# A change to a kernel

A Trainium2 kernel in raw Bass. Each change is traced through the code before it is run; then its result is given, and at the end why.

## The inputs

The reference program's inputs, by name, type and shape:

~~~text
x: float32 [6250, 256]
src: int32 [206250]
dst: int32 [206250]
edge_weight1: float32 [206250, 1]
L0_gnn_Wq: float32 [256, 256]
L0_gnn_bq: float32 [256]
L0_gnn_Wk: float32 [256, 256]
L0_gnn_bk: float32 [256]
L0_gnn_Wv: float32 [256, 256]
L0_gnn_bv: float32 [256]
L0_gnn_Wo: float32 [256, 256]
L0_gnn_bo: float32 [256]
L0_mix_w_qkv: float32 [1536, 256]
L0_mix_w_out: float32 [256, 512]
L0_mix_b_out: float32 [256]
L0_ffn_gate_w: float32 [256, 8]
L0_ffn_gate_b: float32 [8]
L0_ffn_w1: float32 [8, 256, 1024]
L0_ffn_b1: float32 [8, 1024]
L0_ffn_w2: float32 [8, 1024, 256]
L0_ffn_b2: float32 [8, 256]
~~~

## The kernel

This version passes the check below. Parts that the changes do not touch are left out, as marked.

~~~python
import concourse.bass as bass
from concourse import mybir
from contextlib import ExitStack
N = 6250
NT = 49
NP = NT * 128
E = 206250
NB = 1612
NBP = 1664
EP = NBP * 128
D = 256
H = 8
C = 977
CP = 1024
CE = 978
J = 8
RING = 6
ROW = 520
BLK = 64
MB = 72
TW = 5
HR = 258
XW = 514
BATCHES = ((0, 1), (1, 2), (2, 4), (4, 6), (6, 7))
AHEAD = 35
MIX = 16
AUX = 8
CH = 300
QI = 320
WIDE = 50 * QI + 4 * J * ROW
ROW_WAITS = (10, 10, 10, 8)
EPS = 1e-5
BIG = 1e30
class Sem:
    def __init__(self, handle):
        self.h = handle
        self.n = 0
    def inc(self, ins, k=1):
        ins.then_inc(self.h, k)
        self.n += k
        return (self, self.n)
class Waits:
    def __init__(self):
        self.seen = {}
    def __call__(self, eng, *tokens):
        for tok in tokens:
            if tok is None:
                continue
            s, v = tok
            key = (id(eng), id(s))
            if self.seen.get(key, 0) < v:
                eng.wait_ge(s.h, v)
                self.seen[key] = v
def gps_layer_kernel(nc, x, src, dst, wall, ball, wmix, wqm, wout, wo, bo, b_out, gate_w, gate_b, w1, b1, w2, b2, out):
    f32 = mybir.dt.float32
    bf16 = mybir.dt.bfloat16
    f32r = mybir.dt.float32r
    i32 = mybir.dt.int32
    i16 = mybir.dt.int16
    u16 = mybir.dt.uint16
    ALU = mybir.AluOpType
    ACT = mybir.ActivationFunctionType
    AX = mybir.AxisListType
    V, S, T, G, Y = nc.vector, nc.scalar, nc.tensor, nc.gpsimd, nc.sync
    ctx = ExitStack()
    with ctx:
        sems = {}
        def sem(name):
            sems[name] = Sem(ctx.enter_context(nc.semaphore(name)))
            return sems[name]
        A = ctx.enter_context(nc.sbuf_tensor("arena", [128, 53008 - WIDE], f32))
        with nc.sbuf_tensor("halves", [128, WIDE], f32r) as HL:
            pass
        R12 = ctx.enter_context(nc.sbuf_tensor("wide", [128, WIDE], f32))
        top = [0]
        def take(n):
            top[0] += n
            assert top[0] <= 53008 - WIDE, top[0]
            return A[:, top[0] - n:top[0]]
        def r3(ap, b):
            return ap.rearrange("p (a b) -> p a b", b=b)
        def dram(name, shape, dt=f32):
            return nc.dram_tensor(name, shape, dt, kind="Internal").ap()
        ps = [ctx.enter_context(nc.psum_tensor(f"ps{i}", [128, 512], f32)) for i in range(8)]
        kv_d = dram("kv_d", [NP, ROW])
        q_d = dram("q_d", [NP, QI])
        dst_d = dram("dst_d", [NBP, 128], i32)
        src_d = dram("src_d", [NBP, 128], i32)
        xn_d = dram("xn_d", [NP, D])
        base_d = dram("base_d", [NP, D])
        at_d = dram("at_d", [NP, D])
        hb_d = dram("hb_d", [H * CP, HR])
        sv, sa, sp, sg = sem("sv"), sem("sa"), sem("sp"), sem("sg")
        wait = Waits()
        def v(ins):
            return sv.inc(ins)
        def a(ins):
            return sa.inc(ins)
        def g(ins):
            return sg.inc(ins)
        def dma(eng, o, i, s, **kw):
            return s.inc(eng.dma_start(o, i, **kw), 16)
        def product(o, pairs, first=True, last=True):
            for i, (l, r) in enumerate(pairs):
                m = T.matmul(o, l, r, start=(first and i == 0), stop=(last and i == len(pairs) - 1))
            return m
        R0 = take(12544)
        R1 = R12[:, 0:50 * QI]
        R2 = R12[:, 50 * QI:WIDE]
        R3 = take(3848 + TW * (CH + 2) // 2)
        IDX = R12[:, WIDE - 3200:WIDE]
        xnT = R0.rearrange("p (t k n) -> p t k n", k=2, n=128)
        some = A[:, top[0]:top[0] + 264]
        finite = A[:, top[0]:top[0] + 512]
# ... lines 115 to 118 left out
        M = r3(M_flat, 256)
# ... lines 120 to 145 left out
        def temp(n):
            pre[0] += n
            assert pre[0] <= 2048
            return R3[:, pre[0] - n:pre[0]]
# ... lines 150 to 177 left out
        v(V.tensor_scalar(out=ident128, in0=ident, scalar1=128.0, scalar2=None, op0=ALU.mult))
# ... lines 179 to 181 left out
        v(V.tensor_scalar(out=valid, in0=e0, scalar1=float(N - 48 * 128), scalar2=None, op0=ALU.is_lt))
        v(V.tensor_scalar(out=e1, in0=e0, scalar1=1.0, scalar2=None, op0=ALU.is_equal))
        v(V.tensor_copy(pidx, e0))
        v(V.tensor_scalar(out=big49, in0=e0, scalar1=float(NT), scalar2=1000.0, op0=ALU.is_equal, op1=ALU.mult))
# ... lines 186 to 189 left out
        def load_x(grp, q=Y):
            b = grp % 3
            if grp < 6:
                r = x[grp * 896:(grp + 1) * 896, :].rearrange("(t p) d -> p t d", p=128)
                return dma(q, xbuf[b], r, s_x[b])
            r = x[grp * 896:grp * 896 + 768, :].rearrange("(t p) d -> p t d", p=128)
            dma(q, xbuf[b][:, 0:6, :], r, s_x[b])
            return dma(q, xbuf[b][0:N - 48 * 128, 6, :], x[48 * 128:N, :], s_x[b])
        t_x = {0: load_x(0, S)}
        s_w = sem("s_w")
        W = r3(R2[:, 0:1536], 768)
        bal = R2[:, 1536:2304]
        wmx = r3(R2[:, 2304:4352], 1024)
# ... lines 203 to 238 left out
        st = take(42)
        mv = take(14)
        rs, nmr = take(7), temp(7)
        def spread(xt, js):
            for i in js:
                last = v(V.bn_stats(st[:, 6 * i:6 * i + 6], xt[:, i, :]))
            wait(V, last)
            for i in js:
                v(V.bn_aggr(mv[:, 2 * i:2 * i + 2], st[:, 6 * i:6 * i + 6]))
        def inverse_root(o, i, eps=None):
            wait(S, a(S.activation(o, i, ACT.Ln, bias=epsc if eps is None else eps)))
            return a(S.activation(o, o, ACT.Exp, scale=-0.5))
        def root(n):
            wait(S, (sv, sv.n))
            return inverse_root(rs[:, 0:n], r3(mv, 2)[:, 0:n, 1])
        def center(xt, i, o=None):
            wait(V, (sv, sv.n))
            o = xt if o is None else o
            return v(V.tensor_scalar(out=o[:, i, :], in0=xt[:, i, :], scalar1=mv[:, 2 * i:2 * i + 1],
                                     scalar2=rs[:, i:i + 1], op0=ALU.subtract, op1=ALU.mult))
        def norm(xt, n, o=None):
            spread(xt, range(n))
            wait(V, root(n))
            for i in range(n):
                last = center(xt, i, o)
            return last
# ... lines 265 to 321 left out
        QUARTERS = [(0, 13), (13, 26), (26, 39), (39, 50)]
        more = [None]
        t_kv = []
        def pump(n=1):
            for _ in range(n):
                if more[0] is not None and next(more[0], "end") == "end":
                    more[0] = None
        s_rows = [sem(f"s_row{i}") for i in range(4)]
        t_rows = []
        def take_rows(t_blk):
            wait(G, t_blk, t_ed)
            for q, (c0, c1) in enumerate(QUARTERS):
                for c in range(c0, c1):
                    t = s_rows[q].inc(G.indirect_dma_start(out=rows[:, c, :], out_offset=None, in_=dst_d,
                                                           in_offset=bass.IndirectOffsetOnAxis(ap=blki[:, c:c + 1], axis=0)), 16)
                t_rows.append(t)
        def take_own(t_rp):
            wait(G, t_rp, t_src)
            for c in range(NT):
                t_own = s_ix.inc(G.indirect_dma_start(out=own[c // 32][:, c % 32, :], out_offset=None, in_=src_d,
                                                      in_offset=bass.IndirectOffsetOnAxis(ap=rpc[:, c:c + 1], axis=1)), 16)
            return t_own
        def keep_own(t_own):
            wait(Y, t_own)
            ids_of = q_d.rearrange("(p c) d -> p c d", c=NT)
            dma(Y, ids_of[:, 0:32, 256:QI], own[0].bitcast(f32), s_own)
            t_own_.append(dma(Y, ids_of[:, 32:NT, 256:QI], own[1].bitcast(f32), s_own))
        def ranks():
# ... lines 350 to 396 left out
            wait(V, t)
            v(V.tensor_tensor(part_f[:, 0:NT], start_[:, 0:NT], part_f[:, 0:NT], ALU.subtract))
            wait(T, t)
            t_base = sp.inc(T.matmul(ps[7][:, 0:1], tri, start_[:, NT - 1:NT], start=True, stop=True))
            yield
            yield
# ... lines 403 to 418 left out
            for q in range(14):
                if q < 13:
                    b = ps[5 + 2 * (q % 2)]
                    wait(T, read.get(q - 2))
                    for i in range(min(4, NT - 4 * q)):
                        c = 4 * q + i
                        T.matmul(b[:, i * 128:(i + 1) * 128], start_hi[:, c:c + 1].to_broadcast([128, 128]), ident128, start=True, stop=False)
                        T.matmul(b[:, i * 128:(i + 1) * 128], start_lo[:, c:c + 1].to_broadcast([128, 128]), identb, start=False, stop=False)
                        m = T.matmul(b[:, i * 128:(i + 1) * 128], trib, OHc[:, c, :], start=False, stop=True)
                    made[q] = sp.inc(m)
                if q >= 1:
                    u = q - 1
# ... lines 431 to 444 left out
            wait(V, t)
            for c0, c1 in QUARTERS:
                c1 = min(c1, NT)
                t = v(V.tensor_tensor(low[:, c0:c1, :], iota.unsqueeze(1).to_broadcast([128, c1 - c0, 128]),
                                      rest[:, c0:c1].unsqueeze(2).to_broadcast([128, c1 - c0, 128]), ALU.is_equal))
                yield
            found, sorted_ = {}, ps[7]
            def spread_values(q):
                c0, c1 = QUARTERS[q]
                c1 = min(c1, NT)
                n = c1 - c0
                wait(V, (sv, sv.n))
                t = v(V.tensor_tensor(high[:, 0:n, :], iota[:, 0:NT].unsqueeze(1).to_broadcast([128, n, NT]),
                                      part_f[:, c0:c1].unsqueeze(2).to_broadcast([128, n, NT]), ALU.is_equal))
                wait(V, t, found.get(q - 2))
                spread_to[q] = v(V.tensor_tensor(spreadv[q % 2][:, 0:n, :, :], high[:, 0:n, :].unsqueeze(2).to_broadcast([128, n, 3, NT]),
                                                 vals[:, c0:c1, :].unsqueeze(3).to_broadcast([128, n, 3, NT]), ALU.mult))
                yield
            def place(q):
                c0, c1 = QUARTERS[q]
                c1 = min(c1, NT)
                wait(T, spread_to[q])
                for c in range(c0, c1):
                    m = T.matmul(sorted_[:, 0:3 * NT], low[:, c, :], spreadv[q % 2][:, c - c0, :, :].rearrange("p c n -> p (c n)"),
                                 start=(c == 0), stop=(c == NT - 1))
                    if c - c0 == (c1 - c0) // 2:
                        sp.inc(m)
                        yield
                found[q] = sp.inc(m)
            keep_own(t_own)
            spread_to = {}
            for q in range(5):
                if q < 4:
                    yield from spread_values(q)
                if q > 0:
                    yield from place(q - 1)
                    yield
            yield
            yield
            yield from tables(found[3], r3(sorted_[:, 0:3 * NT], NT))
        qi = r3(R1, QI)
        qs = qi[:, :, 0:256]
        own = [r3(R2[:, 4352:6400], BLK).bitcast(i32), r3(R3[:, 2048:2048 + (NT - 32) * BLK], BLK).bitcast(i32)]
        s_ix, s_own, s_q, s_q0 = sem("s_ix"), sem("s_own"), sem("s_q"), sem("s_q0")
        t_own_ = []
        maskT = R3[:, 2048:2048 + (NT + 1) * MB // 2].bitcast(bf16).rearrange("p (t c j) -> p t c j", c=BLK // J, j=J + 1)
        rpc = temp(50).bitcast(i32)
        ind = temp(CH)
        nth = R3[:, 32:32 + CH]
        nrow, last_, few = R3[0:1, 2560:2560 + CH], R3[0:1, 2976:2976 + CH + 4], R3[0:1, 3400:3400 + NT]
        spot = R3[0:1, 2048:2048 + CH]
        tabC = R3[0:1, 3848:3848 + TW * (CH + 2) // 2].bitcast(i16).rearrange("p (c w) -> p c w", w=TW)
        tabF = R3[0:1, 3848:3848 + TW * (CH + 2) // 2].bitcast(u16)
        t_rg = [None]
        def tables(t_tb, digit):
            t = v(V.memset(degS, 0.0))
            v(V.memset(rpS, float(E)))
            fx, fy = sml[0][:, 0:NT], sml[2][:, 0:NT]
            wait(V, t_tb, t, (sv, sv.n))
            v(V.tensor_copy(fx, digit[:, 0, :]))
            v(V.tensor_copy(rpS[:, 0:NT], digit[:, 1, :]))
            v(V.tensor_copy(degS[:, 0:NT], digit[:, 2, :]))
            wait(V, (sv, sv.n))
            t_ds = v(V.tensor_copy(permS[:, 0:NT], fx))
            wait(V, t_h0, *t_own_)
            t_q49 = v(V.memset(qi[:, NT, :], 0.0))
            wait(G, t_q49, t_ds, *t_own_, *t_qs)
            for c in range(NT):
                (s_q0 if c < RING else s_q).inc(G.indirect_dma_start(out=qi[:, c, :], out_offset=None, in_=q_d,
                                                                     in_offset=bass.IndirectOffsetOnAxis(ap=permS[:, c:c + 1], axis=0)), 16)
            yield
            wait(T, t_ds)
            t = sp.inc(T.transpose(ps[5][0:50, 0:128], degS, ident))
            yield
            yield
            wait(V, t)
            mxd = sml[2]
            mtmp = sml[0]
            t = v(V.tensor_reduce(mxd[0:50, 0:1], ps[5][0:50, 0:128], AX.X, ALU.max))
            wait(V, t)
            t = v(V.tensor_scalar(out=mxd[0:50, 1:2], in0=mxd[0:50, 0:1], scalar1=float(J - 1), scalar2=float(J), op0=ALU.add, op1=ALU.max))
            wait(V, t)
            t = v(V.tensor_copy(mxd[0:50, 2:3].bitcast(i32), mxd[0:50, 1:2]))
# ... lines 528 to 536 left out
            T.matmul(ps[5][0:1, 128:178], mxd[0:50, 4:5], ident[0:50, 0:50], start=True, stop=True)
            t = sp.inc(T.matmul(ps[5][0:50, 192:193], tri[0:50, 0:50], mxd[0:50, 5:6], start=True, stop=True))
            t_i = v(V.tensor_copy(nth[:, 0:128], iota))
            for i in range(1, 3):
# ... lines 541 to 549 left out
            t = v(V.tensor_tensor(pe, pf, mxd[0:50, 5:6], ALU.add))
            v(V.scalar_tensor_tensor(out=cf[:, 0:1], in0=pf, scalar=-8.0, in1=mxd[0:50, 6:7], op0=ALU.mult, op1=ALU.subtract))
            v(V.tensor_scalar(out=cf[:, 2:3], in0=pidx[0:50, :], scalar1=-64.0, scalar2=None, op0=ALU.mult))
            v(V.tensor_scalar(out=cf[:, 1:2], in0=pidx[0:50, :], scalar1=-64.0, scalar2=None, op0=ALU.mult))
# ... lines 554 to 558 left out
            v(V.scalar_tensor_tensor(out=cf[:, 1:2], in0=pf, scalar=8.0, in1=cf[:, 1:2], op0=ALU.mult, op1=ALU.add))
            t = v(V.scalar_tensor_tensor(out=ind[0:50, :], in0=nth[0:50, :], scalar=pe, in1=ind[0:50, :], op0=ALU.is_ge, op1=ALU.subtract))
            wait(T, t)
            made_ = []
            for i in range(3):
                made_.append(sp.inc(T.matmul(ps[5 + i][0:1, 0:CH], cf[:, i:i + 1], ind[0:50, :], start=True, stop=True)))
            v(V.tensor_scalar(out=mtmp[0:1, 0:NT], in0=mtmp[0:1, 0:NT], scalar1=0.0, scalar2=None, op0=ALU.max))
            wait(V, (sv, sv.n))
            v(V.tensor_copy(nsl[0:1, 0:NT], mtmp[0:1, 0:NT]))
# ... lines 568 to 572 left out
            wait(T, t)
            made_.append(sp.inc(T.matmul(ps[5][0:1, 0:CH], cf[:, 3:4], ind[0:50, :], start=True, stop=True)))
            wait(V, t, made_[1])
            v(V.memset(last_[:, 0:4], 0.0))
            v(V.tensor_scalar(out=nrow, in0=nrow, scalar1=0.0, scalar2=8.0, op0=ALU.max, op1=ALU.min))
            t = v(V.scalar_tensor_tensor(out=spot, in0=nth[0:1, :], scalar=8.0, in1=ps[6][0:1, 0:CH], op0=ALU.mult, op1=ALU.add))
            wait(V, t)
# ... lines 580 to 604 left out
            t = v(V.tensor_scalar(out=mtmp[0:1, 50:51], in0=mtmp[0:1, 50:51], scalar1=float((MIX + 3 + AUX) * RING - RING - 1),
                                  scalar2=float(RING + 1), op0=ALU.max, op1=ALU.add))
            wait(V, t)
            t = v(V.tensor_scalar(out=mtmp[0:1, 51:52], in0=mtmp[0:1, 50:51], scalar1=65536 // RING + 1.0, scalar2=None, op0=ALU.mult))
            wait(V, t)
            t = v(V.tensor_copy(mtmp[0:1, 52:53].bitcast(i32), mtmp[0:1, 51:52]))
            wait(V, t)
            t_rg[0] = v(V.tensor_scalar(out=nsl[0:1, 62:63], in0=mtmp[0:1, 52:53].bitcast(i32), scalar1=16, scalar2=None, op0=ALU.arith_shift_right))
            yield
            wait(V, t_h0)
            v(V.memset(maskT[:, :, :, J], 0.0))
            t_nch = v(V.tensor_tensor(maskT[:, :, :, 0:J],
                                      r3(iota[:, 0:BLK], J).unsqueeze(1).to_broadcast([128, NT + 1, BLK // J, J]),
                                      degS.unsqueeze(2).unsqueeze(3).to_broadcast([128, NT + 1, BLK // J, J]), ALU.is_ge))
            wait(V, (sv, sv.n))
            t_nch = v(V.memset(maskT[:, :, 0, J], 1.0))
            wait(V, t_nch)
            v(V.tensor_scalar(out=maskT, in0=maskT, scalar1=-BIG, scalar2=None, op0=ALU.mult))
        wait(V, t_w)
        v(V.tensor_scalar(out=W[:, :, 512:768], in0=W[:, :, 512:768], scalar1=32.0 ** -0.5, scalar2=None, op0=ALU.mult))
        t_bl = v(V.tensor_scalar(out=bal[:, 512:768], in0=bal[:, 512:768], scalar1=32.0 ** -0.5, scalar2=None, op0=ALU.mult))
        t_W = t_bl
        wait(V, t_W)
        stage = [R2[:, 9984 + 776 * i:9984 + 776 * (i + 1)] for i in range(3)]
        stv = [st_[:, 256:520].rearrange("p (h e) -> p h e", e=33) for st_ in stage]
        for i in range(3):
            v(V.memset(stv[i][:, :, 32], 1.0))
        s_sq, s_st = [[sem(f"{n}{i}") for i in range(3)] for n in ("s_sq", "s_st")]
        t_qs, t_st = [None] * 3, [None] * 3
        t_q, t_mm, t_ev = {}, {}, {}
        t_xT = {}
        t_tp = {}
        W0 = r3(R0[:, 8320:10368], 1024)
        mean = R3[:, 0:32]
        def mix_mean():
            wait(V, t_w2)
            t = v(V.tensor_reduce(mean, wmx.rearrange("p k (g d) -> p (k g) d", d=64), AX.X, ALU.add))
            wait(V, t)
            return v(V.tensor_scalar(out=mean, in0=mean, scalar1=1.0 / 64, scalar2=None, op0=ALU.mult))
        def center_s(xt, i, t_nm):
            wait(S, t_nm)
            return a(S.activation(xt[:, i, :], xt[:, i, :], ACT.Identity, bias=nmr[:, i:i + 1], scale=rs[:, i:i + 1]))
        def query(u):
            b = ps[u % 4][:, 0:256]
            wait(T, t_xT[u], t_q.get(u - 4), t_W)
            tm = sp.inc(product(b, [(xnT[:, u, k, :], W[:, k, 512:768]) for k in range(2)]))
            wait(V, tm, t_qs[u % 3])
            t_q[u] = v(V.tensor_tensor(stage[u % 3][:, 520:776], b, bal[:, 512:768], ALU.add))
            wait(Y, t_q[u])
            t_qs[u % 3] = dma(Y, q_d[u * 128:(u + 1) * 128, 0:256], stage[u % 3][:, 520:776], s_sq[u % 3])
        def key_value(u):
            wait(T, t_q[max(z for z in range(NT) if z % 4 == u % 4)], t_ev.get(u - 4))
            t_mm[u] = sp.inc(product(ps[u % 4][:, :], [(xnT[:, u, k, :], W[:, k, 0:512]) for k in range(2)]))
        def key_value_out(u):
            b = ps[u % 4]
            wait(V, t_mm[u], t_st[u % 3])
            v(V.tensor_tensor(stage[u % 3][:, 0:256], b[:, 0:256], bal[:, 0:256], ALU.add))
            t_ev[u] = v(V.tensor_tensor(stv[u % 3][:, :, 0:32], r3(b[:, 256:512], 32), r3(bal[:, 256:512], 32), ALU.add))
            wait(Y, t_ev[u])
            t_st[u % 3] = dma(Y, kv_d[u * 128:(u + 1) * 128, :], stage[u % 3][:, 0:ROW], s_st[u % 3])
        s_xn = sem("s_xn")
        t_nm = {}
        s_hz = sem("s_hz")
        wait(Y, t_em)
        t_h0 = dma(Y, hb_d[0:512, :].rearrange("(p j) d -> p (j d)", p=128), blank, s_hz)
        more[0] = ranks()
        for grp in range(7):
            for j in range(7):
                t = grp * 7 + j
                if grp > 0 and j + 2 < 7:
                    t_n[grp, j + 2] = center_s(xbuf[grp % 3], j + 2, t_nm[grp])
                if grp + 1 < 7 and j in (2, 3, 4):
                    wait(V, t_x[grp + 1])
                    spread(xbuf[(grp + 1) % 3], range(0, 2) if j == 2 else range(2, 4) if j == 3 else range(4, 7))
                if grp + 1 < 7 and j == 5:
                    wait(S, t_n[grp, 6])
                    t_sq_ = root(7)
                if grp + 1 < 7 and j == 6:
                    wait(V, t_sq_)
                    t_nm[grp + 1] = v(V.scalar_tensor_tensor(out=nmr, in0=r3(mv, 2)[:, :, 0], scalar=-1.0, in1=rs, op0=ALU.mult, op1=ALU.mult))
                    for i in range(2):
                        t_n[grp + 1, i] = center_s(xbuf[(grp + 1) % 3], i, t_nm[grp + 1])
                pt = ps[(6, 4)[t % 2]]
                wait(T, t_n[grp, j] if grp else t_n[0, 6], t_xT.get(t - 2), t_id)
                for k in range(2):
                    t_tp[t] = sp.inc(T.transpose(pt[:, k * 128:(k + 1) * 128], xbuf[grp % 3][:, j, k * 128:(k + 1) * 128], ident))
                wait(S, t_tp[t])
                t_xT[t] = a(S.activation(xnT[:, t, :, :], r3(pt[:, 0:256], 128), ACT.Copy))
                if t > 0:
                    query(t - 1)
                pump()
            if grp + 3 < 7:
                if grp + 3 == 6:
                    wait(V, t_tp[grp * 7 + 6])
                    wait(Y, v(V.memset(xbuf[0][:, 6, :], 0.0)))
                wait(Y, t_tp[grp * 7 + 6])
                t_x[grp + 3] = load_x(grp + 3)
        query(NT - 1)
        for u in range(NT + 1):
            if u < NT:
                key_value(u)
            if u > 0:
                key_value_out(u - 1)
            if u % 3 == 1 and u // 3 < 7:
                grp = u // 3
                wait(Y, t_xT[grp * 7 + 6])
                dma(Y, xn_d[grp * 896:(grp + 1) * 896, :].rearrange("(t p) d -> p t d", p=128), r3(R0[:, grp * 1792:(grp + 1) * 1792], 256), s_xn)
            pump(2)
            if u == 43:
                t_wm = mix_mean()
                wait(V, (s_xn, s_xn.n), t_wm, t_mm[40])
                V.memset(st[:, 16:17], 64 * EPS)
                t_wm = v(V.tensor_tensor(W0.rearrange("p k (g d) -> p (k g) d", d=64), wmx.rearrange("p k (g d) -> p (k g) d", d=64),
                                         mean.unsqueeze(2).to_broadcast([128, 32, 64]), ALU.subtract))
        while more[0] is not None:
            pump()
        e_fr = sem("e_fr").h
        def grant(n, *tokens):
            wait(T, *tokens)
            for _ in range(n):
                T.nop().then_inc(e_fr, 1)
        grant(RING - 1, t_ev[NT - 1], *t_st, (s_xn, s_xn.n), t_wm)
        kvb = [b.rearrange("p (j n) -> p j n", n=ROW) for b in
               [z[:, i * J * ROW:(i + 1) * J * ROW] for z, i in ((R2, 0), (R0, 0), (R0, 1), (R2, 2), (R2, 3), (R2, 1))]]
        kvv = [b[:, :, 256:ROW].rearrange("p j (h e) -> p j h e", e=33) for b in kvb]
        prod = R3[:, 0:2048]
        slow, kvs, q_row, o_row = prod[:, 0:256], prod[:, 256:256 + ROW], prod[:, 776:776 + QI], prod[:, 1096:1352]
        sp_ = R0[:, 12416:12512]
        mo = [R0[:, 11392:11648], *means]
        aT = r3(R0[:, 11648:11904], 128)
        acc3 = acc.rearrange("p (h e) -> p h e", e=33)
        psE = [ps[0], ps[1], ps[5]]
        xm = [R0[:, 8320 + 512 * i:8576 + 512 * i] for i in range(RING)]
        xr = [R0[:, 8576 + 512 * i:8832 + 512 * i] for i in range(RING)]
        brow = R0[0:1, 11904:12416]
        xw_ = [r3(b, 128) for b in (R0[:, 10368:10624], R0[:, 10624:10880], R1[:, NT * QI:NT * QI + 256])]
        raw = R0[:, 10880:11392]
        wq_s, wou_s = r3(R0[:, 8320:9344], 256), r3(R0[:, 9344:10368], 256)
        T1 = R0[:, 10368:11392]
        dsb = R0[:, 11904:12416]
        kv_sb = [M_flat, dsb]
        k_ps, v_ps = ps[4][:, 0:256], ps[4][:, 256:512]
        ssq, rr_, eps64 = st[:, 0:8], st[:, 8:16], st[:, 16:17]
        xm3 = [r3(b, 128) for b in xm]
        S_ps = S_sb
        S3 = S_ps.rearrange("p (j h) -> p j h", h=8)
        p_ps = ps[3][:, 0:8 * J]
        p3 = p_ps.rearrange("p (j h) -> p j h", h=8)
        D3 = Db.rearrange("p (j h) -> p j h", h=8)
        q_ps = ps[2][:, 0:256]
        qsf = R1
        ixf = R1.bitcast(i32)
        mkf = R3[:, 2048:2048 + (NT + 1) * MB // 2].bitcast(bf16)
        base_ps = [ps[4][:, 0:256], ps[7][:, 0:256]]
        def esem(n):
            return sem("e_" + n).h
        e_arr = [esem(f"arr{i}") for i in range(RING)]
        e_d, e_e, e_pv, e_sc, e_al, e_dm = [esem(n) for n in ("d", "e", "pv", "sc", "al", "dm")]
        e_prod, e_red, e_mask, e_max, e_n0, e_n1, e_n2, e_n3 = [esem(n) for n in
            ("prod", "red", "mask", "max", "n0", "n1", "n2", "n3")]
        e_fin, e_tp, e_at, e_wo, e_ao = [esem(n) for n in ("fin", "tp", "at", "wo", "ao")]
        e_x, e_bs = [[esem(f"{n}{i}") for i in range(RING)] for n in ("x", "bs")]
# ... lines 767 to 774 left out
        XH = R12[:, 0:NT * XW].rearrange("p (t w) -> p t w", w=XW)
        s_x2 = [sem(f"s_x2_{i}") for i in range(7)]
        s_we = [sem("s_we0"), sem("s_we1")]
        w1r, w2r = r3(R0[:, 0:2048], 1024), r3(R0[:, 2048:4096], 256)
        t_x2 = {}
        def place(c):
            return (c + AHEAD) % NT
        def tiles_of(grp):
            return slice(place(7 * grp), place(7 * grp) + 7)
        def attention_in(grp):
            t_x2[grp] = dma(Y, XH[:, tiles_of(grp), 0:256], at_d[grp * 896:grp * 896 + 896, :].rearrange("(t p) d -> p t d", p=128), s_x2[grp])
        def base_in(grp):
            n_, r0, c0 = (7 if grp < 6 else 6), grp * 896 + 128, place(7 * grp)
            t_x2[grp] = dma(Y, XH[:, c0:c0 + n_, 256:512], base_d[r0:r0 + 128 * n_, :].rearrange("(t p) d -> p t d", p=128), s_x2[grp])
            if grp == 6:
                t_x2[grp] = dma(Y, XH[:, place(48), 256:512], base_d[0:128, :], s_x2[grp])
        loop = ExitStack()
        block = loop.enter_context(nc.Block())
        def regs(e, pre, names, init):
            out_ = []
            for n, i in zip(names, init):
                r = e.alloc_register(pre + n)
                e.reg_mov(r, i)
                out_.append(r)
            return out_
        def val(e, r, hi=1 << 24):
            return e.snap(r, min_val=0, max_val=hi)
        UNITS = 2 * NT
        def aligned(e, kind, end, hint=False):
            return nc.Fori(0, end, engines=(kind,))
        def rounds(e, pre, body, step, between, aux=AUX, kind=None):
            def turns(end, hint=False):
                return aligned(e, kind, end, hint) if kind is not None else e.Fori(0, end)
# ... lines 808 to 823 left out
        def late_tiles(e, ns, tl, tile):
            e.reg_mov(tl, 0)
            e.reg_load(ns, nsl[0:1, 0:1])
            with e.While(lambda: val(e, ns) > 0):
                e.reg_add(ns, ns, BLK)
                tile()
                e.reg_add(tl, tl, 1)
                e.reg_load(ns, nsl[0:1, bass.ds(val(e, tl, NT), 1)])
        def late_rows(e, ns, row_):
            with e.While(lambda: val(e, ns) > 0):
                row_()
                e.reg_add(ns, ns, -1)
        @block.sync
        def _(e):
            p, u, bs, last = regs(e, "y_", ["p", "u", "bs", "last"], [0, 0, 0, 0])
            def tile_in(k):
                e.dma_start(xm[k], xn_d[bass.ds(val(e, u, 47 * 128), 128), :]).then_inc(e_x[k], 16)
                e.dma_start(xr[k], x[bass.ds(val(e, u, 47 * 128), 128), :]).then_inc(e_x[k], 16)
                e.reg_add(u, u, 128)
# ... lines 843 to 849 left out
            for k in range(RING):
                e.nop().then_inc(e_ix, 1)
            e.wait_ge(sv.h, t_wm[1])
            e.wait_ge(s_xn.h, s_xn.n)
            used, w, hz = regs(e, "y_", ["used", "w", "hz"], [2, 0, 512])
            e.wait_ge(s_hz.h, 16)
            def mix_in(i):
                e.dma_start(xw_[i], xn_d[bass.ds(val(e, w, 47 * 128), 128), :].rearrange("p (k n) -> p k n", n=128)).then_inc(e_xw[i], 16)
                e.reg_add(w, w, 128)
            for i in range(3):
# ... lines 860 to 867 left out
            e.wait_ge(e_kv, UNITS - 6)
            e.dma_start(xw_[0], xn_d[48 * 128:NP, :].rearrange("p (k n) -> p k n", n=128)).then_inc(e_xw[0], 16)
            e.wait_ge(e_kv, UNITS)
            e.dma_start(wq_s, kpart(wqm)).then_inc(e_wm, 16)
            e.dma_start(wou_s, kpart(wout)).then_inc(e_wm, 16)
            e.wait_ge(e_kv, UNITS + 3)
            e.dma_start(xm[RING - 1], xn_d[48 * 128:NP, :]).then_inc(e_xs, 16)
            e.dma_start(xr[RING - 1][0:N - 48 * 128, :], x[48 * 128:N, :]).then_inc(e_xs, 16)
            e.dma_start(xr[RING - 1][N - 48 * 128:128, :], x[0:NP - N, :]).then_inc(e_xs, 16)
# ... lines 877 to 913 left out
                def fetch(j):
                    e.indirect_dma_start(out=kvb[k][:, j, :], out_offset=None, in_=kv_d,
                                         in_offset=bass.IndirectOffsetOnAxis(ap=ixb[k][:, j:j + 1], axis=0)).then_inc(e_arr[k], 16)
# ... lines 917 to 923 left out
            def late_row():
                e.reg_add(so, so, 1)
                e.reg_add(w2, w2, 16)
                e.wait_ge(e_so, so)
                e.nop().then_inc(e_dm, 1)
                e.indirect_dma_start(out=ixs, out_offset=None, in_=src_d, in_offset=bass.IndirectOffsetOnAxis(ap=offi, axis=1)
                                     ).then_inc(e_si, 16)
                e.wait_ge(e_si, w2)
                e.nop().then_inc(e_dm, 1)
                e.indirect_dma_start(out=kvs, out_offset=None, in_=kv_d, in_offset=bass.IndirectOffsetOnAxis(ap=ixs, axis=0)
                                     ).then_inc(e_sa, 16)
# ... lines 935 to 959 left out
        def _(e):
# ... lines 961 to 966 left out
            e.wait_ge(e_go, 1)
            e.wait_ge(sv.h, t_wm[1])
            e.wait_ge(s_q.h, s_q.n)
            e.wait_ge(s_q0.h, s_q0.n)
            e.activation(q_ps, qsf[:, 0:256], ACT.Copy).then_inc(e_q, 1)
            e.wait_ge(e_n0, 1)
            def tile_end():
                with e.If_eq(f_, 1):
                    e.reg_add(tp, tp, 1)
                    e.wait_ge(e_tp, tp)
                    e.activation(aT, r3(ps[6][:, 0:256], 128), ACT.Copy).then_inc(e_at, 1)
                    e.wait_ge(e_wo, tp)
                    e.activation(qsf[:, bass.ds(val(e, o_at, NT * QI), 256)], ps[6][:, 256:512], ACT.Copy).then_inc(e_ao, 1)
                    e.reg_add(o_at, o_at, QI)
            def base_out(k):
                e.reg_add(bc, bc, 1)
                e.reg_add(bd, bd, 1)
                e.wait_ge(e_bp, bc)
                e.activation(xm[k], base_ps[k % 2], ACT.Copy).then_inc(e_bc, 1)
                e.wait_ge(e_bc, bd)
                e.dma_start(base_d[bass.ds(val(e, u, 48 * 128), 128), :], xm[k]).then_inc(e_bs[k], 16)
                e.reg_add(u, u, 128)
            def take_raw():
                e.wait_ge(e_ks, g_)
                e.wait_ge(e_kv, g_)
                e.activation(raw, ps[4][:, :], ACT.Copy).then_inc(e_ke, 1)
# ... lines 993 to 1025 left out
            def record():
                e.reg_add(g_, g_, 1)
                e.reg_add(gn, gn, 1)
                e.load([f_, qa, ix_], tabF[:, bass.ds(val(e, g_, CH - 14) * TW + 2, 3)])
            def query():
                return e.activation(q_ps, qsf[:, bass.ds(val(e, qa, NT * QI), 256)], ACT.Copy)
            def indices(k):
                e.activation(ixb[k], ixf[:, bass.ds(val(e, ix_, NT * QI + 320 - J), J)], ACT.Copy).then_inc(e_ix, 1)
# ... lines 1034 to 1053 left out
            def first_out():
                for k in range(RING):
                    body(k, aux=k > 0)
            def last_out():
                base_out(RING - 2)
                base_out(RING - 1)
# ... lines 1060 to 1063 left out
            def late_row():
                e.reg_add(sd, sd, 1)
                e.wait_ge(e_sd, sd)
                e.activation(sp_[:, 32:48], sp_[:, 16:32], ACT.Exp).then_inc(e_se, 1)
            def late_tile():
                e.reg_add(ld, ld, 1)
                late_rows(e, ns, late_row)
                e.wait_ge(l_tp, ld)
                e.activation(aT, r3(ps[6][:, 0:256], 128), ACT.Copy).then_inc(l_at, 1)
                e.wait_ge(l_wo, ld)
                e.activation(o_row, ps[6][:, 256:512], ACT.Copy).then_inc(l_ao, 1)
# ... lines 1075 to 1083 left out
            def base_of(k):
                o = base_ps[k % 2]
                e.matmul(o, ident, xr[k], start=True, stop=False)
                for i in range(2):
                    e.matmul(o, xm3[k][:, i, :], M[:, i, :], start=False, stop=False)
                e.matmul(o, ones[0:1, :], brow[:, 0:256], start=False, stop=False)
                e.matmul(o, ones[0:1, :], brow[:, 256:512], start=False, stop=True).then_inc(e_bp, 1)
            def keys_values(slot, half):
                for o, c in ((k_ps, 256 * half), (v_ps, 512 + 256 * half)):
                    for i in range(2):
                        m = e.matmul(o, xw_[slot][:, i, :], W0[:, i, c:c + 256], start=(i == 0), stop=(i == 1))
                m.then_inc(e_kv, 1)
            def dots(half, last=False):
                for i in range(2):
                    c = 256 * half + 128 * i
                    m = e.matmul(ps[7][:, c:c + 128], kv_sb[half][:, 128 * i:128 * i + 128], kv_sb[half][:, 256 + 128 * i:384 + 128 * i],
                                 start=False, stop=(last and i == 1))
                return m
# ... lines 1102 to 1105 left out
            def mix_step(i):
                e.wait_ge(e_ks, cg)
                dots((i + 1) % 2)
                t = (i + 1) // 2
                if i % 2 == 1:
                    e.wait_ge(e_xw[t % 3], mw)
                e.wait_ge(e_ke, cg)
                keys_values(t % 3, (i + 1) % 2)
# ... lines 1114 to 1136 left out
            def first_base():
                e.wait_ge(e_ke, UNITS + 3)
                e.wait_ge(e_br, 32)
                e.wait_ge(e_xs, 48)
                base_of(RING - 1)
            def turn(k):
                e.reg_add(tp, tp, 1)
                e.wait_ge(e_fin, tp)
                e.nop().then_inc(e_dm, 1)
                e.wait_ge(e_ao, tp)
                e.transpose(ps[6][:, 0:128], mo[k % 3][:, 0:128], ident)
                e.transpose(ps[6][:, 128:256], mo[k % 3][:, 128:256], ident).then_inc(e_tp, 1)
            def project():
                e.wait_ge(e_at, tp)
                e.matmul(ps[6][:, 256:512], aT[:, 0, :], wo_s[:, 0, :], start=True, stop=False)
                e.matmul(ps[6][:, 256:512], aT[:, 1, :], wo_s[:, 1, :], start=False, stop=True).then_inc(e_wo, 1)
            def record():
                e.reg_add(cg, cg, 1)
                e.load([f_], tabF[:, bass.ds(val(e, cg, CH - 14) * TW + 2, 1)])
# ... lines 1156 to 1186 left out
            def late_tile():
                e.reg_add(ld, ld, 1)
                e.wait_ge(e_ao, NT + 1)
                e.nop().then_inc(e_dm, 1)
                e.wait_ge(l_fin, ld)
                e.transpose(ps[6][:, 0:128], mo[0][:, 0:128], ident)
                e.transpose(ps[6][:, 128:256], mo[0][:, 128:256], ident).then_inc(l_tp, 1)
                e.wait_ge(l_at, ld)
                e.matmul(ps[6][:, 256:512], aT[:, 0, :], wo_s[:, 0, :], start=True, stop=False)
                e.matmul(ps[6][:, 256:512], aT[:, 1, :], wo_s[:, 1, :], start=False, stop=True).then_inc(l_wo, 1)
            late_tiles(e, ns, tl, late_tile)
        @block.vector
        def _(e):
# ... lines 1200 to 1218 left out
            def link(ins):
                e.reg_add(sl, sl, 1)
                ins.then_inc(e_sl, 1)
                e.wait_ge(e_sl, sl)
            def divide(out_, done):
                e.tensor_scalar(out=rin, in0=acc3[:, :, 32], scalar1=1e-30, scalar2=None, op0=ALU.max).then_inc(e_n2, 1)
                e.wait_ge(e_n2, tf)
                e.reciprocal(rin, rin).then_inc(e_n3, 1)
                e.wait_ge(e_n3, tf)
                e.tensor_tensor(out_.rearrange("p (h d) -> p h d", d=32), acc3[:, :, 0:32],
                                rin.unsqueeze(2).to_broadcast([128, 8, 32]), ALU.mult).then_inc(done, 1)
            def scores(k, count, arrived):
                e.wait_ge(e_arr[k], arrived)
                e.tensor_tensor(prod.rearrange("p (j n) -> p j n", n=256), kvb[k][:, :, 0:256],
                                q_ps.unsqueeze(1).to_broadcast([128, J, 256]), ALU.mult).then_inc(e_prod, 1)
                e.wait_ge(e_prod, count)
                e.tensor_reduce(S_ps[:, 0:8 * J], prod.rearrange("p (n d) -> p n d", d=32), AX.X, ALU.add).then_inc(e_red, 1)
            scores(0, 1, 16 * J)
            def record(k):
                e.reg_add(cg, cg, 1)
                e.reg_add(c6, c6, 1)
                e.load([arr, p, f_], tabF[:, bass.ds(val(e, cg, CH - 14) * TW, 3)])
            def total(k):
                e.wait_ge(e_fr, c6)
                e.tensor_tensor(acc, acc, psE[(k + 1) % 3][:, 0:264], ALU.add).then_inc(e_sc, 1)
            def tile_end(k):
                with e.If_eq(f_, 1):
                    e.reg_add(tf, tf, 1)
                    e.wait_ge(e_sc, cg)
                    divide(mo[k % 3], e_fin)
            def fade(k):
                e.wait_ge(e_sc, cg)
                e.tensor_tensor(acc3, acc3, alpha[(k + 3) % RING].unsqueeze(2).to_broadcast([128, 8, 33]), ALU.mult).then_inc(e_al, 1)
            def body(k):
                b = (k - 1) % RING
# ... lines 1254 to 1258 left out
                e.wait_ge(e_e, cg)
                e.tensor_tensor(kvv[b], kvv[b], p3.unsqueeze(3).to_broadcast([128, J, 8, 33]), ALU.mult).then_inc(e_pv, 1)
                e.wait_ge(e_red, cg)
                e.tensor_tensor(S3[:, 0:J + 1, :], S3[:, 0:J + 1, :], m_now.unsqueeze(2).to_broadcast([128, J + 1, 8]), ALU.add
                                ).then_inc(e_mask, 1)
                e.wait_ge(e_mask, cg)
                e.tensor_reduce(peak, S_ps.rearrange("p (j h) -> p h j", h=8), AX.X, ALU.max).then_inc(e_max, 1)
                e.wait_ge(e_max, cg)
                e.tensor_tensor(D3, S3[:, 0:J + 1, :], peak.unsqueeze(1).to_broadcast([128, J + 1, 8]), ALU.subtract).then_inc(e_d, 1)
                e.wait_ge(e_d, cg)
                e.tensor_copy(S3[:, J, :], peak)
# ... lines 1270 to 1338 left out
        for grp in range(2, 7):
# ... lines 1340 to 1353 left out
        v(V.tensor_scalar(out=rev, in0=iota[:, 0:8], scalar1=-1.0, scalar2=8.0, op0=ALU.mult, op1=ALU.add))
# ... lines 1355 to 1359 left out
        v(V.tensor_scalar(out=void, in0=valid, scalar1=-16384.0, scalar2=16384.0, op0=ALU.mult, op1=ALU.add))
# ... lines 1361 to 1366 left out
        def seq(ins):
            wait(V, v(ins))
        gate_ps = [ps[7], ps[2]]
        def turn_h(u):
            pt = ps[4 + u % 3]
            wait(T, t_h[u], t_hT.get(u - 3))
            for k in range(2):
                m = T.transpose(pt[:, k * 128:(k + 1) * 128], XH[:, place(u), 256 + k * 128:256 + (k + 1) * 128], ident)
            t_ = sp.inc(m)
            wait(S, t_, t_lg.get(u - 3))
            t_hT[u] = a(S.activation(hT[u % 3], r3(pt[:, 0:256], 128), ACT.Copy))
        def gate(u):
            wait(T, t_hT[u], t_ld.get(u // 7 - 2))
            for k in range(2):
                m = T.matmul(gate_ps[u // 7 % 2][:, u % 7 * 8:u % 7 * 8 + 8], hT[u % 3][:, k, :], gw[:, k, :], start=(k == 0), stop=(k == 1))
            t_lg[u] = sp.inc(m)
        def logits(grp):
            wait(V, t_lg[grp * 7 + 6])
            t_ld[grp] = v(V.tensor_tensor(e3(L)[:, grp * 7:grp * 7 + 7, :], e3(gate_ps[grp % 2][:, 0:56]),
                                          gbias.unsqueeze(1).to_broadcast([128, 7, 8]), ALU.add))
# ... lines 1387 to 1438 left out
        def advance():
            if routes and next(routes[0], "end") == "end":
                routes.pop(0)
# ... lines 1442 to 1445 left out
        def spread2(grp):
            s2, mv2 = st2[grp % 2], mvs[grp % 2]
            wait(V, t_x2[grp], t_h.get(grp * 7 - 8))
            part = XH[:, tiles_of(grp), :]
            t_sum[grp] = v(V.tensor_tensor(part[:, :, 0:256], part[:, :, 0:256], part[:, :, 256:512], ALU.add))
            wait(V, t_sum[grp])
            for i in range(7):
                last = v(V.bn_stats(s2[:, 6 * i:6 * i + 6], part[:, i, 0:256]))
            wait(V, last)
            for i in range(7):
                v(V.bn_aggr(mv2[:, 2 * i:2 * i + 2], s2[:, 6 * i:6 * i + 6]))
            return (sv, sv.n)
        def root2(grp, t_):
            wait(S, t_)
            return inverse_root(rss[grp % 2], r3(mvs[grp % 2], 2)[:, :, 1])
        def scale2(grp, t_):
            r = rss[grp % 2]
            wait(V, t_)
            return v(V.scalar_tensor_tensor(out=nms[grp % 2], in0=r3(mvs[grp % 2], 2)[:, :, 0], scalar=-1.0, in1=r, op0=ALU.mult, op1=ALU.mult))
        def out_group(grp):
            wait(Y, t_sum[grp])
            if grp < 6:
                return dma(Y, out[grp * 896:(grp + 1) * 896, :].rearrange("(t p) d -> p t d", p=128), XH[:, tiles_of(grp), 0:256], s_o)
            dma(Y, out[grp * 896:grp * 896 + 768, :].rearrange("(t p) d -> p t d", p=128), XH[:, place(42):place(48), 0:256], s_o)
            return dma(Y, out[48 * 128:N, :], XH[0:N - 48 * 128, place(48), 0:256], s_o)
        def center_h(u):
            i, b = u % 7, u // 7 % 2
            t_h[u] = a(S.activation(XH[:, place(u), 256:512], XH[:, place(u), 0:256], ACT.Identity, bias=nms[b][:, i:i + 1], scale=rss[b][:, i:i + 1]))
# ... lines 1474 to 1488 left out
        def load_w(e, i):
            wait(Y, t_ws[i].get(e - 1))
            t_wl[i][e] = dma(Y, (w1r, w2r)[i], kpart((w1, w2)[i][e]), s_we[i])
        def split(eng, inc, hi, lo, x):
            wait(eng, inc(eng.tensor_copy(hi, x)))
            return inc(eng.tensor_tensor(lo, x, hi.bitcast(f32), ALU.subtract))
        def split_w(e, i):
            w, hi, lo = [z[:, o:o + 2048] for z, o in ((R0, 2048 * i), (HL, (25344, 20480)[i]), (HL, (27392, 22528)[i]))]
            wait(G, t_wl[i][e], (t_l1, t_l2)[i].get(e - 1))
            for c in range(0, 2048, 256):
                t = g(G.tensor_copy(hi[:, c:c + 256], w[:, c:c + 256]))
            wait(G, t)
            for c in range(0, 2048, 256):
                t_ws[i][e] = g(G.tensor_tensor(lo[:, c:c + 256], w[:, c:c + 256], hi[:, c:c + 256].bitcast(f32), ALU.subtract))
# ... lines 1503 to 1539 left out
        def load_r(e):
            wait(Y, t_sc, t_o, t_xp.get(e - 2), *t_y.get(e - 2, ()))
            r = hb_d[e * CP:(e + 1) * CP, :].rearrange("(j p) d -> p j d", p=128)
            first = dma(Y, rowb[e % 2][0], r[:, 0:4, :], s_rf[e % 2])
            return first, dma(Y, rowb[e % 2][1], r[:, 4:8, :], s_re[e % 2])
# ... lines 1545 to 1548 left out
        def turn(e, jj):
            wait(T, t_rl[e][jj])
            for k in range(2):
                b = ps[k]
                wait(T, bank_free.get(k))
                for j in range(4):
                    m = T.transpose(b[:, j * 128:(j + 1) * 128], rowb[e % 2][jj][:, j, k * 128:(k + 1) * 128], ident)
                t_xp[e] = sp.inc(m)
                wait(V, t_xp[e], t_l1.get(e - 1))
                bank_free[k] = split(V, v, *[z[:, k, jj * 512:(jj + 1) * 512] for z in (xh, xl)], b[:, :])
            t_xc[e] = bank_free[1]
        COLS = [(0, 490), (490, 488)]
# ... lines 1561 to 1571 left out
        for e in range(8):
# ... lines 1573 to 1579 left out
            for f in range(8):
                for n, (c0, cw) in enumerate(COLS):
                    i = 2 + (f * 2 + n) % 4
                    wait(T, bank_free.get(i))
                    fs, cs = slice(f * 128, (f + 1) * 128), slice(c0, c0 + cw)
                    t = sp.inc(product(ps[i][:, 0:cw], [(l[:, k, fs], r[:, k, cs]) for k in range(2)
                                                        for l, r in ((w1h, xh), (w1h, xl), (w1l, xh))]))
                    wait(S, t, t_l2.get(e - 1), t_hs.get(e * 8 + f - 2))
                    for o in (hf[f % 2][:, cs], hh[:, f, cs]):
                        bank_free[i] = a(S.activation(o, ps[i][:, 0:cw], ACT.Relu, bias=b1_s[:, e * 8 + f:e * 8 + f + 1]))
# ... lines 1590 to 1596 left out
            for j in range(0, 8, 2):
# ... lines 1598 to 1600 left out
                q = e * 4 + j // 2
                wait(T, bank_free.get(i))
                for jj in (j, j + 1):
                    js = slice(jj * 128, (jj + 1) * 128)
# ... lines 1605 to 1611 left out
                y = yv[q % 4]
                wait(V, t_l2[e], t_yq.get(q - 4))
                bank_free[i] = v(V.tensor_tensor(r3(y, 256), r3(ps[i][:, :], 256),
                                                 b2_s[:, e * 256:(e + 1) * 256].unsqueeze(1).to_broadcast([128, 2, 256]), ALU.add))
# ... lines 1616 to 1635 left out
def kernel(x, src, dst, edge_weight1, L0_gnn_Wq, L0_gnn_bq, L0_gnn_Wk, L0_gnn_bk, L0_gnn_Wv, L0_gnn_bv, L0_gnn_Wo,
# ... lines 1637 to 1654 left out
    for name, arr in arrays.items():
        arr = np.ascontiguousarray(arr)
        feed["in_" + name] = arr
        args.append(nc.dram_tensor("in_" + name, arr.shape, mybir.dt.from_np(arr.dtype), kind="ExternalInput").ap())
    out = nc.dram_tensor("out_0", (N, D), mybir.dt.float32, kind="ExternalOutput").ap()
# ... lines 1660 to 1663 left out
~~~

## The check

Each version is built for the chip and then run in the instruction-level simulator with its race detector on. The run must end, and the outputs must be finite and agree with the reference within bounds. A version can fail by a data race, a semaphore race, a deadlock, NaN or inf, wrong values, a read of memory that it has not written, or a refusal by the build. The simulator fills memory that was never written with NaN and refuses most reads of bytes that still belong to an earlier tile.

## Change 1, to the kernel above

~~~diff
--- before.py
+++ after.py
@@ -28,7 +28,7 @@
 CH = 300
 QI = 320
 WIDE = 50 * QI + 4 * J * ROW
-ROW_WAITS = (10, 10, 10, 8)
+ROW_WAITS = (14, 12, 12, 10)
 EPS = 1e-5
 BIG = 1e30
 class Sem:
@@ -481,6 +481,8 @@
                     yield
             yield
             yield
+            while len(t_q) < NT:
+                yield
             yield from tables(found[3], r3(sorted_[:, 0:3 * NT], NT))
         qi = r3(R1, QI)
         qs = qi[:, :, 0:256]
@@ -645,18 +647,18 @@
             wait(S, t_nm)
             return a(S.activation(xt[:, i, :], xt[:, i, :], ACT.Identity, bias=nmr[:, i:i + 1], scale=rs[:, i:i + 1]))
         def query(u):
-            b = ps[u % 4][:, 0:256]
-            wait(T, t_xT[u], t_q.get(u - 4), t_W)
+            b = ps[2 + u % 2][:, 0:256]
+            wait(T, t_xT[u], t_q.get(u - 2), t_W)
             tm = sp.inc(product(b, [(xnT[:, u, k, :], W[:, k, 512:768]) for k in range(2)]))
             wait(V, tm, t_qs[u % 3])
             t_q[u] = v(V.tensor_tensor(stage[u % 3][:, 520:776], b, bal[:, 512:768], ALU.add))
             wait(Y, t_q[u])
             t_qs[u % 3] = dma(Y, q_d[u * 128:(u + 1) * 128, 0:256], stage[u % 3][:, 520:776], s_sq[u % 3])
         def key_value(u):
-            wait(T, t_q[max(z for z in range(NT) if z % 4 == u % 4)], t_ev.get(u - 4))
-            t_mm[u] = sp.inc(product(ps[u % 4][:, :], [(xnT[:, u, k, :], W[:, k, 0:512]) for k in range(2)]))
+            wait(T, t_ev.get(u - 2))
+            t_mm[u] = sp.inc(product(ps[u % 2][:, :], [(xnT[:, u, k, :], W[:, k, 0:512]) for k in range(2)]))
         def key_value_out(u):
-            b = ps[u % 4]
+            b = ps[u % 2]
             wait(V, t_mm[u], t_st[u % 3])
             v(V.tensor_tensor(stage[u % 3][:, 0:256], b[:, 0:256], bal[:, 0:256], ALU.add))
             t_ev[u] = v(V.tensor_tensor(stv[u % 3][:, :, 0:32], r3(b[:, 256:512], 32), r3(bal[:, 256:512], 32), ALU.add))
@@ -692,30 +694,25 @@
                 t_xT[t] = a(S.activation(xnT[:, t, :, :], r3(pt[:, 0:256], 128), ACT.Copy))
                 if t > 0:
                     query(t - 1)
-                pump()
+                    key_value(t - 1)
+                    key_value_out(t - 1)
+                pump(3)
             if grp + 3 < 7:
                 if grp + 3 == 6:
                     wait(V, t_tp[grp * 7 + 6])
                     wait(Y, v(V.memset(xbuf[0][:, 6, :], 0.0)))
                 wait(Y, t_tp[grp * 7 + 6])
                 t_x[grp + 3] = load_x(grp + 3)
+            wait(Y, t_xT[grp * 7 + 6])
+            dma(Y, xn_d[grp * 896:(grp + 1) * 896, :].rearrange("(t p) d -> p t d", p=128), r3(R0[:, grp * 1792:(grp + 1) * 1792], 256), s_xn)
         query(NT - 1)
-        for u in range(NT + 1):
-            if u < NT:
-                key_value(u)
-            if u > 0:
-                key_value_out(u - 1)
-            if u % 3 == 1 and u // 3 < 7:
-                grp = u // 3
-                wait(Y, t_xT[grp * 7 + 6])
-                dma(Y, xn_d[grp * 896:(grp + 1) * 896, :].rearrange("(t p) d -> p t d", p=128), r3(R0[:, grp * 1792:(grp + 1) * 1792], 256), s_xn)
-            pump(2)
-            if u == 43:
-                t_wm = mix_mean()
-                wait(V, (s_xn, s_xn.n), t_wm, t_mm[40])
-                V.memset(st[:, 16:17], 64 * EPS)
-                t_wm = v(V.tensor_tensor(W0.rearrange("p k (g d) -> p (k g) d", d=64), wmx.rearrange("p k (g d) -> p (k g) d", d=64),
-                                         mean.unsqueeze(2).to_broadcast([128, 32, 64]), ALU.subtract))
+        key_value(NT - 1)
+        key_value_out(NT - 1)
+        t_wm = mix_mean()
+        wait(V, (s_xn, s_xn.n), t_wm, t_mm[40])
+        V.memset(st[:, 16:17], 64 * EPS)
+        t_wm = v(V.tensor_tensor(W0.rearrange("p k (g d) -> p (k g) d", d=64), wmx.rearrange("p k (g d) -> p (k g) d", d=64),
+                                 mean.unsqueeze(2).to_broadcast([128, 32, 64]), ALU.subtract))
         while more[0] is not None:
             pump()
         e_fr = sem("e_fr").h
~~~

### Trace

1. Hunks in order.
   - `ROW_WAITS` rises from 38 to 48 in total. It touches left-out lines of `ranks`.
   - `while len(t_q) < NT: yield` goes in before `tables`, which uses `ps[5]`..`ps[7]`, `qi` (R1) and G's gathers.
   - `query` moves from banks `u % 4` to `2 + u % 2`, with bank reuse gated by `t_q.get(u - 2)`.
   - `key_value` and `key_value_out` move to bank `u % 2`, gated by `t_ev.get(u - 2)`; the `t_q` wait goes.
   - K/V work joins the group loop, `pump()` becomes `pump(3)`, and the `xn_d` stores go at the end of each group.
   - The 50-trip loop goes. `mix_mean` and the W0 write (R0 8320:10368) come once, before the final pumps.

2. The ROW_WAITS sum must be checked: 10+10+10+8 = 38 and 14+12+12+10 = 48, so 10 more yields. The consumer is in `ranks`, partly left out. Sequence correctness at the row waits rests on tokens such as `t_rows`. The loop now gives 49·3 = 147 pumps, where the old schedule had given 49 + 44·2 = 137 before the W0 write.

3. Can the gate spin for ever? In the group loop, `query(t - 1)` leaves `t_q` with 48 entries at t = 48. `query(NT - 1)` makes it 49 before `while more[0] is not None`. The loop therefore leaves the gate. `t_q` is assigned before `more[0] = ranks()` is first advanced, so the closure name is bound.

4. What does the gate protect? `wait(G, t_q49, t_ds, *t_own_, *t_qs)` precedes gathers of all rows of `q_d`. With 49 queries issued, `t_qs` holds the tokens of u = 46, 47, 48. Earlier stores are covered because `wait(V, tm, t_qs[u % 3])` awaited each slot's earlier store. Every `q_d` row is therefore written before the gather. The ID columns are covered by `t_own_`.

5. PSUM for queries. u = 0 uses `ps[2]`, u = 1 `ps[3]`, u = 2 `ps[2]` after `t_q[0]`, the V read that frees it. At u = 24 the token is `t_q[22]`; at u = 48, `t_q[46]`. Every matmul pair with `start` on k = 0 is a closed group. No K/V product uses these banks.

6. PSUM for K/V. u = 0 uses `ps[0]`, u = 1 `ps[1]`, u = 2 `ps[0]` after `t_ev[0]`. `t_ev[u]` is the second V read, and V is strict FIFO by the Trainium skill's PSUM page, so the first read is covered. u = 48 waits for `t_ev[46]`. A 512-column fp32 product fills exactly one bank.

7. Does `key_value` lose its wait on `xnT` or W? It has neither now. T has just run `wait(T, t_xT[u], ..., t_W)` in `query(u)`, issued before it on the same queue, for u = 0..47 in the loop and u = 48 after it. `t_W` follows V's wait on `t_w`, so the K and V columns are loaded too.

8. Staging. Queries use columns 520:776 of slot `u % 3`, K/V uses 0:520. Slot 0 at u = 3 waits for `t_st[0]` and `t_qs[0]`. The ones at `stv[..., 32]` are set before the loop by V, and the store waits for the later `t_ev`. Distinct semaphores serve the two stores. The ranges stay disjoint.

9. Bank clash with the transposes? `pt` is `ps[6]` or `ps[4]`; printed `ranks` uses 5 and 7. `tables` writes `ps[6]` through `made_[1]`, but only after the gate, when T has waited for `t_xT[48]`, the last read of `ps[6]`. `ps[4]` and `ps[6]` are then free. Unseen `ranks` lines were already running beside queries or, later, K/V products on banks 0..3.

10. The `xn_d` store of group 6 reads R0 10752:12544 after `t_xT[48]`; the store of group 0 waits for `t_xT[6]`. All seven stores precede `wait(V, (s_xn, s_xn.n), ...)`, so the count is 112.

11. W0 overwrites tiles 32 to 40. Its wait has `t_mm[40]`, and `query(40)` is earlier on T. Also V has already waited for `t_mm[48]` in `key_value_out(48)`. The stores from R0 are finished by `s_xn`. The memset of `st[:, 16:17]` follows the last `bn_aggr`, whose completion V saw through `t_sq_`. No reader remains.

12. The moved `t_wm` is a real concern. `tables` now begins after `t_wm`, so a wait on `t_wm[1]` no longer implies anything of `tables`. The sync block does `e.wait_ge(sv.h, t_wm[1])`, then `mix_in(i)`, and `xw_[2]` is `R1[:, NT * QI:NT * QI + 256]`, the bytes of `t_q49`'s memset. Is the memset still ordered before that DMA? The lines before, 843-849, are left out. They stand ahead of six nops on `e_ix`, after the allocation of `last`. A wait on `s_q0` or `t_rg[0]` there would close it, since G waits for `t_q49` before any `s_q0` gather and `t_rg[0]` is later on `sv`. The printed lines neither show nor exclude such a wait.

13. Other readers of `t_wm`. Scalar also waits for `e_go`, `s_q.n` and `s_q0.n` before `qsf`, so its query data are ordered after the gathers. The table counts have their own exported token `t_rg[0]`. For K/V buffers, `t_wm` is now stronger, as all `t_ev` precede it; `grant` also names `t_ev[NT - 1]` and `*t_st`.

14. Does a faster `ranks` meet live `xbuf`? Its later buffers (`low`, `high`, `spreadv`, `own`) are now issued while groups load. `own[0]` is R2 4352:6400, past `wmx`, and below the stages at 9984. `own[1]` is R3 from 2048, past the temps. `keep_own` writes only columns 256:QI of `q_d`. The addresses of `xbuf`, `low` and `high` are in left-out lines, so an alias cannot be decided.

15. Deadlock? Each wait uses a token created by an instruction already issued, so the Python order is itself a valid order. Moving `tables` later adds no wait on a future event.

16. Weighing: banks, staging, the `q_d` gather and W0 close on printed lines. The riskiest new access is the `xw_[2]` DMA against the `t_q49` memset, followed by possible aliasing with `xbuf`; either would be a data race, and neither is established. For the gather, the riskiest closed access, `wait(G, t_q49, t_ds, *t_own_, *t_qs)` behind the new gate closes it. The forecast is a pass, with a data race as the alternative.

Verdict before the run: it passes the check (chance of passing: 64 in 100).

### Result

The version passed the check. It also gave the right result on a Trainium2 chip.

## Why change 1 passed

A near version produced NaN or inf:

~~~text
NonfiniteError: q_d has 10496 nan elements, 25.624999999999996% of the runs that the gather moves
~~~

From that version to this one:

~~~diff
--- before.py
+++ after.py
@@ -482,4 +482,6 @@
             yield
             yield
+            while len(t_q) < NT:
+                yield
             yield from tables(found[3], r3(sorted_[:, 0:3 * NT], NT))
         qi = r3(R1, QI)
~~~

The risk is the gather of `q_d` in `tables`. `wait(G, t_q49, t_ds, *t_own_, *t_qs)` can name only stores already issued when Python advances the generator; a query issued later has no token to wait on.

The older kernel pumped `ranks` once per tile, so only 49 pumps fell inside the query loop, and most came after `query(NT - 1)`; this likely kept `tables` late. The change uses `pump(3)`, 147 pumps inside that loop, so the generator can arrive before query 48.

The near version lacks only `while len(t_q) < NT: yield`. Its message fits: one gather moves 128 rows of `QI` = 320, or 40960 elements; 10496 is 41 rows times the 256 query columns, and 10496/40960 = 25.625%. So 41 rows lacked query data while the ID columns, covered by `t_own_`, were not NaN. Which pump reached `tables` is not printed.

With the gate, `t_q` has 49 keys first, `t_qs` covers tiles 46, 47 and 48, and `wait(V, tm, t_qs[u % 3])` has covered each earlier store in its slot. The deciding rule, from the code, is that a wait built from current tokens covers only work already issued.

The trace in hindsight. The forecast was right. Steps 3 and 4 decided it: the gate ends at 49 entries, and the last `t_qs` tokens then cover every row of `q_d`. The near run confirms that the gate is needed. Recounted: 38 and 48, 147 and 137, 112, tiles 32 to 40 all hold. Steps 2, 12 and 14 rested partly on left-out lines; the passing run reports no race for the `xw_[2]` load or the `xbuf` buffers, though the lines that order the load and those that give the buffers' addresses remain unprinted. Step 16 ranked the `xw_[2]` load as riskiest, ahead of the gather that the near run broke.

To carry over. When a generator's work is interleaved more tightly with its producers, check that every producer has been issued before a wait collects the tokens current at that moment.
